# A change to a kernel

A Trainium2 kernel in raw Bass. Each change is traced through the code before it is run; then its result is given, and at the end why.

## The inputs

From the reference program:

~~~python
kernel_name = 'mk_macaron_d1_jaxref_r8_10a83b'
~~~

The reference program's inputs, by name, type and shape:

~~~text
L0_attn_x: float32 [16, 512, 128]
L0_attn_Wq: float32 [128, 128]
L0_attn_bq: float32 [128]
L0_attn_Wk: float32 [128, 128]
L0_attn_bk: float32 [128]
L0_attn_Wv: float32 [128, 128]
L0_attn_bv: float32 [128]
L0_attn_Wo: float32 [128, 128]
L0_attn_bo: float32 [128]
L0_attn_rel_emb: float32 [511, 8]
L0_ffn_ln_gamma: float32 [128]
L0_ffn_ln_beta: float32 [128]
L0_ffn_router_w: float32 [8, 128]
L0_ffn_gate_up_w: float32 [8, 768, 128]
L0_ffn_down_w: float32 [8, 128, 384]
L0_ffn_shared_gate_up_w: float32 [256, 128]
L0_ffn_shared_down_w: float32 [128, 128]
~~~

## The kernel

This version passes the check below. Parts that the changes do not touch are left out, as marked.

~~~python
from contextlib import ExitStack
import numpy as np
import concourse.bass as bass
from concourse import mybir
F32 = mybir.dt.float32
F32R = mybir.dt.float32r
BF16 = mybir.dt.bfloat16
I32 = mybir.dt.int32
U32 = mybir.dt.uint32
ALU = mybir.AluOpType
ACT = mybir.ActivationFunctionType
AX = mybir.AxisListType.X
P = 128
D = 128
B, L = 16, 512
TOK = B * L
NT = TOK // P
JT = L // P
NB = NT // JT
E, FF, SFF = 8, 384, 128
TOPK = 2
FC = FF // P
TR = 2 * P
REG = TOK + TR
ET = (TOPK * TOK) // TR + E
DX = D + 1
NPAD = (TR // P) * E
SPARE = NPAD + (TR // P) * (ET - (TOPK * TOK) // TR)
JP = 2 * JT
H, HD = 16, 8
MAXLEN = 256
LN_EPS = 1e-5
A8 = 8
NQ = L // A8
GT = 16
NG = NQ // GT
RELW = L + NQ - 1
KEYS32 = L // 32
REC = 3 * L
RING = 3
NPAIR = 3
BANKS = 2 * NPAIR
NS = 8
AHEAD = 2
VAT = (5, 13)
XT = 14
class Sems:
    def __init__(self, nc, ctx, prefix):
        self.nc, self.ctx, self.prefix, self.made = nc, ctx, prefix, {}
    def __call__(self, name):
        if name not in self.made:
            self.made[name] = self.ctx.enter_context(self.nc.semaphore(f"{self.prefix}_{name}"))
        return self.made[name]
def wait(eng, *pairs):
    pairs = [(s, v) for s, v in pairs if not (isinstance(v, int) and v <= 0)]
    for _, v in pairs:
        if not isinstance(v, int):
            eng.compute_val(v)
    for s, v in pairs:
        eng.wait_ge(s, v)
class Step:
    def __init__(self, lap, r):
        self.i, self.r = lap, r
    def n(self, off=0):
        return self.i * 4 + (self.r + off)
    def slot(self, off=0, ring=4):
        return (self.r + off) % ring
    def lap(self, off=0):
        return self.i + (self.r + off) // 4
    def pairs(self, off):
        return self.i * 2 + ((self.r + off) // 2 + 1)
    def pair(self, off):
        return (self.r + off) // 2 % 2
    def on(self, off, count):
        return not isinstance(self.i, int) or 0 <= self.n(off) < count
def run_steps(eng, first, last, loop_from, loop_to, emit):
    for s in range(first, loop_from):
        emit(Step(s // 4, s % 4))
    with eng.Fori(loop_from // 4, loop_to // 4) as i:
        for r in range(4):
            emit(Step(i, r))
    for s in range(loop_to, last):
        emit(Step(s // 4, s % 4))
class Chain:
    def __init__(self, eng, sem, base):
        self.eng, self.sem, self.base, self.k = eng, sem, base, 0
    def __call__(self, ins, hold=True):
        ins.then_inc(self.sem, 1)
        self.k += 1
        if hold:
            wait(self.eng, (self.sem, self.base + self.k))
def flat(ap):
    return ap.rearrange("p a b -> p (a b)")
def build(nc, T):
    with ExitStack() as top:
        def sb(ctx, name, shape, dt=F32):
            return ctx.enter_context(nc.sbuf_tensor(name, shape, dt))
        def ps(ctx, name, shape):
            return ctx.enter_context(nc.psum_tensor(name, shape, F32))
        def dram(name, shape):
            return nc.dram_tensor(name, shape, F32).ap()
        XR = sb(top, "residual", [P, NT, D])
# ... lines 103 to 113 left out
        K = dict(nc=nc, T=T, sb=sb, ps=ps, XR=XR, ident=ident, mhalf=mhalf, eps=eps, k1e=k1e, ke2=ke2, gam=gam, bet=bet, xd=xd, yd=yd,
                 rec=rec, otd=otd)
        with nc.semaphore("load_in") as s_in, nc.semaphore("load_c") as s_c, nc.Block() as block:
            @block.sync
            def _(sp):
                xv = T["x"].rearrange("(n p) d -> p n d", p=P)
                for q in range(4):
                    sp.dma_start(XR[:, 16 * q:16 * q + 16, :], xv[:, 16 * q:16 * q + 16, :]).then_inc(s_in, 16)
                sp.wait_ge(s_in, 64)
            @block.scalar
            def _(act):
                act.dma_start(ident[:], T["ident"]).then_inc(s_c, 16)
                act.dma_start(gam[:], T["gamma"]).then_inc(s_c, 16)
                act.dma_start(bet[:], T["beta"]).then_inc(s_c, 16)
                act.wait_ge(s_c, 48)
            @block.vector
            def _(dve):
                for dst, value in ((mhalf, -0.5), (eps, LN_EPS), (k1e, 1.0 + LN_EPS), (ke2, LN_EPS * LN_EPS)):
                    nc.vector.memset(dst[:], value)
        ffn(K, "f1", False)
        attention(K)
        ffn(K, "f2", True)
def ffn(K, tag, last):
    nc, sb = K["nc"], K["sb"]
    with ExitStack() as c:
        R = dict(
            DD=sb(c, tag + "_pdiff", [P, NT]),
# ... lines 141 to 152 left out
def dispatch(K, tag, R, add_attention):
    nc, T, sb, ps, XR, ident, gam, bet, mhalf, k1e, ke2, xd = (
        K[k] for k in ("nc", "T", "sb", "ps", "XR", "ident", "gam", "bet", "mhalf", "k1e", "ke2", "xd"))
    DD, run, Wh, Wl, Wd = (R[k] for k in ("DD", "run", "Wh", "Wl", "Wd"))
    tag = tag + "d"
    WCH = E * 2 * FF // NB
    with ExitStack() as c:
# ... lines 160 to 177 left out
        M = [sb(c, f"{tag}_M{q}", [P, JP, E], BF16) for q in range(2)]
# ... lines 179 to 186 left out
        psR = ps(c, tag + "_psR", [P, L])
# ... lines 188 to 195 left out
        S = Sems(nc, c, tag)
# ... lines 197 to 204 left out
        KA, KC, KD, KE = 8, JT, 18, 8
        NW = 10 + 2 * add_attention
        block = c.enter_context(nc.Block())
        @block.sync
        def _(sp):
            for dst, src in ((rT, "routerT"), (w8, "w8"), (erow, "erow"), (tri, "tri"), (ones, "ones"),
                             (sgT, "shG"), (suT, "shU"), (sdT, "shD")):
                sp.dma_start(dst[:], T[src]).then_inc(s_w, 16)
            sp.dma_start(run[:], T["erow"]).then_inc(s_w, 16)
            sp.dma_start(tid[:], T["tid"]).then_inc(s_w, 16)
            if add_attention:
                sp.dma_start(wo[:], T["WoT"]).then_inc(s_w, 16)
                sp.dma_start(bo[:], T["bo"]).then_inc(s_w, 16)
            sp.dma_start(Wf[:], T["WguT"]).then_inc(s_wf, 16)
            sp.dma_start(Wd[:], T["WdT"]).then_inc(s_wf, 16)
            if add_attention:
                def emit(st_):
                    if st_.on(0, NB):
                        wait(sp, (s_o, st_.n(-3)))
                        sp.dma_start(Os[st_.slot()][:], K["otd"][bass.ds(st_.n(), 1), :, :].rearrange(
                            "a p n -> (a p) n")).then_inc(s_os[st_.slot()], 16)
                run_steps(sp, 0, NB, 4, NB, emit)
            sp.wait_ge(s_wf, 32)
        @block.gpsimd
        def _(pool):
            tt = nc.gpsimd.tensor_tensor
            pool.wait_ge(s_w, 16 * NW)
            def emit(s):
                if s.on(0, NB):
                    wait(pool, (s_A, KA * s.n(1)))
                    tt(ve[:], mv[s.slot()][:, :, 1], k1e[:], ALU.mult).then_inc(s_rs, 1)
                    wait(pool, (s_rs, 3 * s.n() + 1))
                    tt(vf[:], ve[:], ke2[:], ALU.add).then_inc(s_rs, 1)
                    wait(pool, (s_rs, 3 * s.n() + 2), (s_C, KC * s.n(-3)))
                    tt(rs[s.slot()][:], vf[:], mhalf[:], ALU.pow).then_inc(s_rs, 1)
                if s.on(-3, NB):
                    wait(pool, (s_nb, s.n(-2)), (s_id, TOPK * s.n(-2)), (s_E, KE * s.pairs(-3)))
                if s.on(-2, NB):
                    wait(pool, (s_C, KC * s.n(-1)))
                    for k in range(TOPK):
                        nc.gpsimd.tensor_copy(n0[k][s.slot(-2)][:, :, D].bitcast(U32),
                                              tid[:, k, bass.ds(JT * s.n(-2), JT)]).then_inc(s_id, 1)
                if s.on(-3, NB):
                    q = s.slot(-3)
                    for j in range(JT):
                        for k in range(TOPK):
                            at = s.slot(-3, 2) * JT + j
                            pool.indirect_dma_start(
                                xd, bass.IndirectOffsetOnAxis(idx[s.pair(-3)][:, k, at:at + 1], 0),
                                n0[k][q][:, j, :], None).then_inc(s_sc[q], 16)
            run_steps(pool, 0, NB + 3, 4, NB, emit)
            for q in range(4):
                pool.wait_ge(s_sc[q], 16 * TOPK * JT * (NB // 4))
        @block.vector
        def _(dve):
# ... lines 260 to 263 left out
            def bc(col):
                return col.unsqueeze(2).broadcast_to([P, JP, E])
            w8b = w8[:].unsqueeze(1).broadcast_to([P, JP, E])
            def emit(s):
                route = s.r % 2 == 1 and s.on(-3, NB)
                if add_attention and s.on(0, NB):
                    x = XR[:, bass.ds(JT * s.n(), JT), :]
                    wait(dve, (s_o, s.n(1)))
                    tt(x, x, psE[:], ALU.add).then_inc(s_oa, 1)
                    wait(dve, (s_oa, s.n(1)))
# ... lines 274 to 302 left out
                if s.on(-2, NB):
                    wait(dve, (s_sg, s.n(-1)), (s_dn, s.n(-3)))
                    tt(h[s.slot(-2, 2)][:], psU[:], sg[s.slot(-2, 2)][:], ALU.mult).then_inc(s_h, 1)
                if route:
                    m1 = v[:, 3, :]
# ... lines 308 to 311 left out
                    def pick(m, out):
                        ch(nc.vector.reduce_max(m, pr[:], AX))
                        ch(tt(eq[:], pr[:], bc(m), ALU.is_equal))
                        ch(tt(eq[:], eq[:], w8b, ALU.mult))
                        ch(nc.vector.reduce_max(v[:, 5, :], eq[:], AX))
                        ch(tt(out, eq[:], bc(v[:, 5, :]), ALU.is_equal))
# ... lines 318 to 324 left out
                if s.on(-3, NB):
                    x = XR[:, bass.ds(JT * s.n(-3), JT), :]
                    wait(dve, (s_dn, s.n(-2)))
                    nc.vector.scalar_tensor_tensor(out=x, in0=psY[:], scalar=0.5, in1=x,
                                                   op0=ALU.mult, op1=ALU.add).then_inc(s_add, 1)
                if route:
                    ce = Chain(dve, s_E, KE * (s.pairs(-3) - 1))
# ... lines 332 to 342 left out
        def _(act):
            act.wait_ge(s_wf, 32)
            def emit(s):
                if s.r % 2 == 1 and s.on(-3, NB):
                    wait(act, (s_D, KD * (s.pairs(-3) - 1) + 2))
                    nc.scalar.activation(ez[:], z[:], ACT.Exp).then_inc(s_ex, 1)
                if s.on(-1, NB):
                    q = s.slot(-1, 2)
                    wait(act, (s_tp, s.n()), (s_gu, s.n(-2)))
                    nc.scalar.activation(nT[q][:], psT[:], ACT.Identity, bias=bet[:], scale=gam[:]).then_inc(s_nT, 1)
                    q4 = s.slot(-1)
                    wait(act, (s_C, KC * s.n()))
                    nc.scalar.activation(n0[1][q4][:, :, 0:D], n0[0][q4][:, :, 0:D], ACT.Copy).then_inc(s_nb, 1)
                if s.on(-1, NB):
                    wait(act, (s_gu, s.n()), (s_h, s.n(-2)))
                    nc.scalar.activation(sg[q][:], psG[:], ACT.Silu).then_inc(s_sg, 1)
                if s.on(0, NB):
                    w = bass.ds(WCH * s.n(), WCH)
                    nc.scalar.activation(Wh[:, w], Wf[:, w], ACT.Copy).then_inc(s_hi, 1)
            run_steps(act, 0, NB + 2, 4, NB, emit)
        @block.tensor
        def _(pe):
            pe.wait_ge(s_w, 16 * NW)
            pe.wait_ge(s_bf, 2)
            def emit(s):
                if s.on(-1, NB):
                    q4, q = s.slot(-1), s.slot(-1, 2)
                    wait(pe, (s_C, KC * s.n()), (s_nT, s.n(-1)))
                    for j in range(JT):
                        t = nc.tensor.transpose(psT[:, j * P:(j + 1) * P], n0[0][q4][:, j, 0:D], ident[:])
                    t.then_inc(s_tp, 1)
                    wait(pe, (s_nT, s.n()), (s_D, KD * (s.pairs(-1) - 2)))
                    for j in range(JT):
                        at = (q * JT + j) * E
                        t = nc.tensor.matmul(psL[s.pair(-1)][:, at:at + E], nT[q][:, j * P:(j + 1) * P], rT[:],
                                             start=True, stop=True)
                    t.then_inc(s_lg, 1)
                    wait(pe, (s_sg, s.n(-1)), (s_h, s.n(-1)))
                    nc.tensor.matmul(psG[:], sgT[:], nT[q][:], start=True, stop=True)
                    nc.tensor.matmul(psU[:], suT[:], nT[q][:], start=True, stop=True).then_inc(s_gu, 1)
                if s.on(-2, NB):
                    q = s.slot(-2, 2)
                    wait(pe, (s_h, s.n(-1)), (s_add, s.n(-2)))
                    for j in range(JT):
                        t = nc.tensor.matmul(psY[:, j, :], h[q][:, j * P:(j + 1) * P], sdT[:], start=True, stop=True)
                    t.then_inc(s_dn, 1)
                if s.r % 2 == 1 and s.on(-3, NB):
                    m = M[s.pair(-3)]
                    wait(pe, (s_D, KD * s.pairs(-3)), (s_E, KE * (s.pairs(-3) - 1)))
                    nc.tensor.matmul(psR[:, 0:JP * E], trib[:], flat(m[:]), start=True, stop=False,
                                     skip_group_check=True)
                    for j in range(JP):
                        r = nc.tensor.matmul(psR[:, (j + 1) * E:(JP + 1) * E], onesb[:],
                                             m[:, j:j + 1, :].broadcast_to([P, JP - j, E]), start=False,
                                             stop=j == JP - 1, skip_group_check=True)
                    r.then_inc(s_rk, 1)
                if add_attention and s.on(1, NB):
                    oproj(s, 1)
            def oproj(s, off):
                q = s.slot(off)
                wait(pe, (s_os[q], 16 * (s.lap(off) + 1)), (s_oa, s.n(off)))
                nc.tensor.matmul(psE[:], ones[0:1, :], bo[:].unsqueeze(1).broadcast_to([1, JT, D]), start=True,
                                 stop=False, skip_group_check=True)
                for j in range(JT):
                    t = nc.tensor.matmul(psE[:, j, :], Os[q][:, j * P:(j + 1) * P], wo[:], start=False,
                                         stop=j == JT - 1, skip_group_check=True)
                t.then_inc(s_o, 1)
            if add_attention:
                oproj(Step(0, 0), 0)
            run_steps(pe, 0, NB + 2, 8, NB - 4 * add_attention, emit)
def tile_map(K, tag, R):
    nc, T, sb, xd = (K[k] for k in ("nc", "T", "sb", "xd"))
    DD, G1, G2, run, tab = (R[k] for k in ("DD", "G1", "G2", "run", "tab"))
    tag = tag + "m"
    with ExitStack() as c:
        erow = sb(c, tag + "_erow", [P, E])
        part = sb(c, tag + "_part", [P, 1])
# ... lines 420 to 431 left out
        S = Sems(nc, c, tag)
# ... lines 433 to 435 left out
        def _(sp):
            for dst, src in ((erow, "erow"), (part, "part"), (lower, "lower"), (tau, "tau"), (sto, "spareto")):
                sp.dma_start(dst[:], T[src]).then_inc(s_w, 16)
            sp.wait_ge(s_sp, 2)
            sp.dma_start(xd[E * REG:, :].rearrange("(c p) d -> p c d", p=P), spare[:, NPAD:, :]).then_inc(s_x, 16)
            sp.wait_ge(s_x, 16)
        @block.scalar
        def _(act):
            nc.scalar.activation(e2[:], DD[:], ACT.Exp).then_inc(s_a, 1)
        @block.gpsimd
        def _(pool):
            nc.gpsimd.memset(spare[:], 0.0).then_inc(s_sp, 1)
            pool.wait_ge(s_sp, 2)
            pool.wait_ge(s_v, 2 * (TR // P))
            for g in range(TR // P):
                for e in range(E):
                    pool.indirect_dma_start(xd, bass.IndirectOffsetOnAxis(pad[:, g, e:e + 1], 0), spare[:, g * E + e, :],
                                            None                                            ).then_inc(s_p, 16)
            pool.wait_ge(s_p, 16 * E * (TR // P))
        @block.vector
        def _(dve):
            ch = Chain(dve, s_v, 0)
            tt, ts = nc.vector.tensor_tensor, nc.vector.tensor_scalar
            cnt, tf, incl = (a[:, k, :] for k in range(3))
            dve.wait_ge(s_w, 80)
            dve.wait_ge(s_sp, 1)
            nc.vector.tensor_copy(spare[:, :, D].bitcast(U32), sto[:]).then_inc(s_sp, 1)
            for g in range(TR // P):
                ch(ts(a[:, 5, :], run[:], part[:], float(g * P), ALU.add, ALU.add))
                ch(nc.vector.tensor_copy(pad[:, g, :], a[:, 5, :]))
            ch(tt(cnt, run[:], erow[:], ALU.subtract))
            ch(ts(ti[:, 0, :], cnt, float(TR - 1), None, ALU.add))
            ch(ts(ti[:, 1, :], ti[:, 0, :], TR.bit_length() - 1, None, ALU.logical_shift_right))
            ch(nc.vector.tensor_copy(tf, ti[:, 1, :]))
            ch(tt(m[:], lower[:], tf.unsqueeze(1).broadcast_to([P, E, E]), ALU.mult))
            ch(nc.vector.reduce_sum(incl, m[:], AX))
            dve.wait_ge(s_a, 1)
            ch(ts(sh[:], e2[:], 1.0, None, ALU.add))
            ch(nc.vector.reciprocal(G2[:], sh[:]))
            ch(ts(G1[:], G2[:], 0.5, None, ALU.mult))
            ch(tt(G2[:], G1[:], e2[:], ALU.mult))
            ex, nb, ok, t0, t1, t2 = (tv[:, k, :] for k in range(6))
            ch(tt(cm[:], tau[:].unsqueeze(2).broadcast_to([1, ET, E]),
                  incl[0:1, :].unsqueeze(1).broadcast_to([1, ET, E]), ALU.is_ge))
            ch(nc.vector.reduce_sum(ex, cm[:], AX))
            ch(tt(cm[:], cm[:], tf[0:1, :].unsqueeze(1).broadcast_to([1, ET, E]), ALU.mult))
            ch(nc.vector.reduce_sum(nb, cm[:], AX))
            ch(ts(ok, ex, float(E), None, ALU.is_lt))
            ch(tt(t0, ex, ok, ALU.mult))
            ch(nc.vector.tensor_copy(tab[:, 0, :], t0))
            ch(ts(t1, ex, float(REG // TR), None, ALU.mult))
            ch(tt(t2, tau[:], nb, ALU.subtract))
            ch(tt(t1, t1, t2, ALU.add))
            ch(ts(t0, tau[:], float(E * REG // TR - (TOPK * TOK) // TR), None, ALU.add))
            ch(tt(t1, t1, t0, ALU.subtract))
            ch(tt(t1, t1, ok, ALU.mult))
            ch(tt(t2, t1, t0, ALU.add))
            ch(nc.vector.tensor_copy(tab[:, 1, :], t2))
def experts(K, tag, R):
    nc, sb, ps, ident, gam, bet, xd, yd = (K[k] for k in ("nc", "sb", "ps", "ident", "gam", "bet", "xd", "yd"))
    tab, Wh, Wl, Wd = (R[k] for k in ("tab", "Wh", "Wl", "Wd"))
    tag = tag + "x"
    NS = TR // P
    with ExitStack() as c:
# ... lines 500 to 514 left out
        S = Sems(nc, c, tag)
# ... lines 516 to 520 left out
        LOOP = (4, ET - 4)
        def expert(eng, s, off):
            return eng.value_load(tab[0:1, 0, bass.ds(s.n(off), 1)], min_val=0, max_val=E - 1)
        @block.sync
        def _(sp):
            def load(s, off):
                q = s.slot(off)
                row = sp.value_load(tab[0:1, 1, bass.ds(s.n(off), 1)], min_val=0, max_val=(E * REG + (SPARE - NPAD) * P) // TR - 1)
                wait(sp, (s_tx, s.n(off - 3)), (s_to, s.n(off - 3)))
                sp.dma_start(Xs[q][:], xd[bass.ds(row * TR, TR), :].rearrange("(g p) d -> p g d", p=P)
                             ).then_inc(s_ld[q], 16)
            for k in range(2):
                load(Step(0, k), 0)
            def emit(s):
                if s.on(2, ET):
                    load(s, 2)
            run_steps(sp, 0, ET, *LOOP, emit)
        @block.gpsimd
        def _(pool):
            nc.gpsimd.memset(none[:], 0).then_inc(s_no, 1)
            pool.wait_ge(s_no, 1)
            def emit(s):
                if s.on(-2, ET):
                    wait(pool, (s_to, s.n(-1)), (s_y, s.n(-1)))
                if s.on(0, ET):
                    q = s.slot()
                    wait(pool, (s_ld[q], 16 * (s.lap() + 1)), (s_st[q], 16 * NS * s.lap()))
                    col = Xs[q][:, :, D].bitcast(U32)
                    nc.gpsimd.tensor_tensor(to[q][:], col, none[:], ALU.add).then_inc(s_to, 1)
                if s.on(-2, ET):
                    q = s.slot(-2)
                    for g in range(NS):
                        pool.indirect_dma_start(yd, bass.IndirectOffsetOnAxis(to[q][:, g:g + 1], 0), Ys[q][:, g, :],
                                                None).then_inc(s_st[q], 16)
            run_steps(pool, 0, ET + 2, 4, ET, emit)
            for q in range(4):
                pool.wait_ge(s_st[q], 16 * NS * (ET // 4))
        @block.tensor
        def _(pe):
            def tx(s, off):
                q = s.slot(off)
                wait(pe, (s_ld[q], 16 * (s.lap(off) + 1)), (s_xf, s.n(off)))
                for g in range(NS):
                    m = nc.tensor.transpose(psX[:, g, :], Xs[q][:, g, 0:D], ident[:])
                m.then_inc(s_tx, 1)
            tx(Step(0, 0), 0)
            def emit(s):
                if s.on(1, ET):
                    tx(s, 1)
                if s.on(0, ET):
                    q = s.slot(0, 2)
                    wait(pe, (s_hl, 3 * s.n(1)))
                    for k in range(FC):
                        for at, (bank, half) in ((k * P, gate_at[k]), (FF + k * P, up_at[k])):
                            dst = psGU[q][bank][:, half, :]
                            wh, wl = (w[:, at:at + P] for w in (Th[q], Tl[q]))
                            nc.tensor.matmul(dst, wh, Xh[q][:], start=True, stop=False)
                            nc.tensor.matmul(dst, wh, Xl[q][:], start=False, stop=False)
                            m = nc.tensor.matmul(dst, wl, Xh[q][:], start=False, stop=True)
                    m.then_inc(s_gu, 1)
                if s.on(-1, ET):
                    q = s.slot(-1, 2)
                    e = expert(pe, s, -1)
                    wait(pe, (s_h, 2 * s.n()), (s_y, s.n(-1)))
                    for k in range(FC):
                        w = Wd[:, bass.ds(e * FC + k, 1), :].rearrange("p o n -> p (o n)")
                        for g in range(NS):
                            m = nc.tensor.matmul(psY[:, g, :], h[q][:, k, g * P:(g + 1) * P], w,
                                                 start=k == 0 and g == 0, stop=k == FC - 1 and g == NS - 1,
                                                 skip_group_check=True)
                    m.then_inc(s_dn, 1)
            run_steps(pe, 0, ET + 1, *LOOP, emit)
        @block.scalar
        def _(act):
            def xf(s, off):
                wait(act, (s_tx, s.n(off + 1)), (s_hl, 3 * s.n(off - 1)))
                nc.scalar.activation(Xf[s.slot(off, 2)][:], flat(psX[:]), ACT.Identity, bias=bet[:], scale=gam[:]
                                     ).then_inc(s_xf, 1)
            def weights(s, off):
                e = expert(act, s, off)
                nc.scalar.activation(Tl[s.slot(off, 2)][:], Wl[:, bass.ds(e * (2 * FF), 2 * FF)].bitcast(F32),
                                     ACT.Copy).then_inc(s_wl, 1)
            for k in range(2):
                weights(Step(0, k), 0)
            xf(Step(0, 0), 0)
            def emit(s):
                if s.on(1, ET):
                    xf(s, 1)
                if s.on(0, ET):
                    q = s.slot(0, 2)
                    wait(act, (s_gu, s.n(1)), (s_h, 2 * s.n(-1)))
                    nc.scalar.activation(sg[q][:, 0:2, :], psGU[q][0][:], ACT.Silu).then_inc(s_sg, 1)
                    nc.scalar.activation(sg[q][:, 2, :], psGU[q][1][:, 0, :], ACT.Silu).then_inc(s_sg, 1)
                if s.on(2, ET):
                    weights(s, 2)
            run_steps(act, 0, ET, *LOOP, emit)
        @block.vector
        def _(dve):
            def hilo(s, off):
                q = s.slot(off, 2)
                e = expert(dve, s, off)
                wait(dve, (s_xf, s.n(off + 1)), (s_gu, s.n(off - 1)))
                nc.vector.tensor_copy(Xh[q][:], Xf[q][:]).then_inc(s_hl, 1)
                nc.vector.tensor_copy(Th[q][:], Wh[:, bass.ds(e * (2 * FF), 2 * FF)].bitcast(F32)).then_inc(s_hl, 1)
                wait(dve, (s_hl, 3 * s.n(off) + 1))
                nc.vector.tensor_tensor(Xl[q][:], Xf[q][:], Xh[q][:].bitcast(F32), ALU.subtract).then_inc(s_hl, 1)
            hilo(Step(0, 0), 0)
            def emit(s):
                if s.on(-2, ET):
                    q4 = s.slot(-2)
                    wait(dve, (s_dn, s.n(-1)), (s_st[q4], 16 * NS * s.lap(-2)))
                    nc.vector.tensor_copy(Ys[q4][:], psY[:]).then_inc(s_y, 1)
                if s.on(1, ET):
                    hilo(s, 1)
                if s.on(0, ET):
                    q = s.slot(0, 2)
                    wait(dve, (s_sg, 2 * s.n() + 1), (s_dn, s.n(-1)))
                    nc.vector.tensor_tensor(h[q][:, 0:2, :], psGU[q][2][:], sg[q][:, 0:2, :], ALU.mult
                                            ).then_inc(s_h, 1)
                    wait(dve, (s_sg, 2 * s.n(1)))
                    nc.vector.tensor_tensor(h[q][:, 2, :], psGU[q][1][:, 1, :], sg[q][:, 2, :], ALU.mult
                                            ).then_inc(s_h, 1)
            run_steps(dve, 0, ET + 2, 8, ET - 4, emit)
def combine(K, tag, R, last):
    nc, T, sb, ps, XR, ident, mhalf, eps, yd, rec = (
        K[k] for k in ("nc", "T", "sb", "ps", "XR", "ident", "mhalf", "eps", "yd", "rec"))
    G1, G2 = R["G1"], R["G2"]
    tag = tag + "c"
    with ExitStack() as c:
        Y = [sb(c, f"{tag}_Y{q}", [P, TOPK, JT, D]) for q in range(4)]
        S = Sems(nc, c, tag)
# ... lines 652 to 654 left out
        KC, KA = 2 * JT, 2 * JT
# ... lines 656 to 673 left out
        def _(sp):
            if not last:
                for dst, src in ((wq, "WqT"), (wk, "WkT"), (wv, "WvT"), (bq, "bq"), (bk, "bk"), (bv, "bv")):
                    sp.dma_start(dst[:], T[src]).then_inc(s_w, 16)
            yv = yd[0:TOPK * TOK, :].rearrange("(k n p) d -> p k n d", k=TOPK, p=P)
            def load(s, off):
                q = s.slot(off)
                wait(sp, (s_cb, KC * s.n(off - 3)))
                for k in range(TOPK):
                    sp.dma_start(Y[q][:, k, :, :], yv[:, k, bass.ds(JT * s.n(off), JT), :]).then_inc(s_ga[q], 16)
            for k in range(2):
                load(Step(0, k), 0)
            def emit(s):
                if s.on(2, NB):
                    load(s, 2)
                if last and s.on(-1, NB):
                    wait(sp, (s_cb, KC * s.n()))
                    ov = T["out"].rearrange("(n p) d -> p n d", p=P)[:, bass.ds(JT * s.n(-1), JT), :]
                    sp.dma_start(ov, XR[:, bass.ds(JT * s.n(-1), JT), :]).then_inc(s_st[s.slot(-1)], 16)
                if not last and s.on(-3, NB):
                    q, b = s.slot(-3), s.n(-3)
                    wait(sp, (s_f, 3 * s.n(-2)), (s_r, s.n(-2)))
                    sp.dma_start(rec[bass.ds(b, 1), :, :].rearrange("a p n -> (a p) n"), rc[q][:]
                                 ).then_inc(s_st[q], 16)
            run_steps(sp, 0, NB + 3, 4, NB - 4, emit)
            for q in range(4):
                sp.wait_ge(s_st[q], 16 * (NB // 4))
        @block.gpsimd
        def _(pool):
            if last:
                return
            def emit(s):
                if s.on(-1, NB):
                    q = s.slot(-1)
                    wait(pool, (s_A, KA * s.n()))
                    nc.gpsimd.tensor_tensor(ve[:], mv[q][:, :, 1], eps[:], ALU.add).then_inc(s_rs, 1)
                    wait(pool, (s_rs, 2 * s.n(-1) + 1), (s_C, JT * s.n(-3)))
                    nc.gpsimd.tensor_tensor(rs[q][:], ve[:], mhalf[:], ALU.pow).then_inc(s_rs, 1)
            run_steps(pool, 0, NB + 1, 4, NB, emit)
        @block.vector
        def _(dve):
            def emit(s):
                if s.on(-1, NB):
                    q = s.slot(-1)
                    wait(dve, (s_ga[q], 16 * TOPK * (s.lap(-1) + 1)))
                    for k, gate in ((0, G1), (1, G2)):
                        for j in range(JT):
                            t = JT * s.n(-1) + j
                            x = XR[:, bass.ds(t, 1), :].rearrange("p o d -> p (o d)")
                            nc.vector.scalar_tensor_tensor(out=x, in0=Y[q][:, k, j, :], scalar=gate[:, bass.ds(t, 1)],
                                                           in1=x, op0=ALU.mult, op1=ALU.add).then_inc(s_cb, 1)
                        wait(dve, (s_cb, KC * s.n(-1) + JT * (k + 1)))
                if last:
                    return
                if s.on(-1, NB):
                    wait(dve, (s_A, KA * s.n(-1)))
                if s.on(-2, NB):
                    q = s.slot(-2)
                    wait(dve, (s_rs, 2 * s.n(-1)), (s_tp, s.n(-3)))
                    for j in range(JT):
                        nc.vector.tensor_scalar(xn[s.slot(-2, 2)][:, j, :],
                                                flat(XR[:, bass.ds(JT * s.n(-2) + j, 1), :]),
                                                mv[q][:, j, 0:1], rs[q][:, j:j + 1], ALU.subtract, ALU.mult
                                                ).then_inc(s_C, 1)
                if s.on(-1, NB):
                    for j in range(JT):
                        nc.vector.bn_stats(st[:, j, :], flat(XR[:, bass.ds(JT * s.n(-1) + j, 1), :])).then_inc(s_A, 1)
                    wait(dve, (s_A, KA * s.n(-1) + JT))
                if s.on(-3, NB):
                    q, q2 = s.slot(-3), s.slot(-3, 2)
                    wait(dve, (s_f, 3 * s.n(-2)), (s_st[q], 16 * s.lap(-3)))
                    nc.vector.transpose(rc[q][:, 2 * L:3 * L], Vf[q2][:]).then_inc(s_r, 1)
                if s.on(-1, NB):
                    for j in range(JT):
                        nc.vector.bn_aggr(mv[s.slot(-1)][:, j, :], st[:, j, :]).then_inc(s_A, 1)
            run_steps(dve, 0, NB + 3, 8, NB, emit)
# ... lines 750 to 752 left out
        def _(act):
            act.wait_ge(s_w, 96)
            nc.scalar.activation(bks[:], bk[:], ACT.Copy, scale=isq).then_inc(s_bk, 1)
            act.wait_ge(s_bk, 1)
            def emit(s):
                if s.on(-2, NB):
                    q2 = s.slot(-2, 2)
                    wait(act, (s_tp, s.n(-1)), (s_mm, 3 * s.n(-2)))
                    nc.scalar.activation(xT[:], psT[:], ACT.Copy).then_inc(s_xT, 1)
                    q = s.slot(-2)
                    wait(act, (s_r, s.n(-3)), (s_st[q], 16 * s.lap(-2)))
                    r = rc[q]
                    for n, (dst, bias, scale) in enumerate(((r[:, 0:L], bq, 1.0), (r[:, L:2 * L], bks, isq),
                                                            (Vf[q2][:], bv, 1.0))):
                        wait(act, (s_mm, 3 * s.n(-2) + n + 1))
                        nc.scalar.activation(dst, psQ[n][:], ACT.Identity, bias=bias[:], scale=scale
                                             ).then_inc(s_f, 1)
            run_steps(act, 0, NB + 2, 4, NB, emit)
        @block.tensor
        def _(pe):
            pe.wait_ge(s_w, 96)
            def emit(s):
                if s.on(-2, NB):
                    wait(pe, (s_C, JT * s.n(-1)), (s_xT, s.n(-2)))
                    for j in range(JT):
                        m = nc.tensor.transpose(psT[:, j * P:(j + 1) * P], xn[s.slot(-2, 2)][:, j, :], ident[:])
                    m.then_inc(s_tp, 1)
                    wait(pe, (s_xT, s.n(-1)), (s_f, 3 * s.n(-2)))
                    for n, w in enumerate((wq, wk, wv)):
                        nc.tensor.matmul(psQ[n][:], w[:], xT[:], start=True, stop=True).then_inc(s_mm, 1)
            run_steps(pe, 0, NB + 2, 4, NB, emit)
def attention(K):
    nc, T, sb, ps, rec, otd = (K[k] for k in ("nc", "T", "sb", "ps", "rec", "otd"))
    with ExitStack() as c:
        R = sb(c, "rel_windows", [P, RELW])
        mask = sb(c, "mask_block", [P, A8])
        maskp = sb(c, "mask_query", [P, A8])
        sel = sb(c, "sum_select", [P, P])
        KT = [sb(c, f"keys{s}", [P, 2, L]) for s in range(RING)]
        QS = [sb(c, f"queries{s}", [P, 2, A8, NQ]) for s in range(RING)]
        VT = [sb(c, f"values{s}", [P, L]) for s in range(RING)]
        SQ = [sb(c, f"stat{s}", [P, 2, A8, A8]) for s in range(NS)]
        nmx = [sb(c, f"neg_max{s}", [P, 2]) for s in range(NPAIR)]
        Pr = [sb(c, f"probs{s}", [P, 2, L]) for s in range(NPAIR)]
        PT = [sb(c, f"probs_T{s}", [P, KEYS32, GT, 4, A8]) for s in range(2)]
        W = sb(c, "values_diag", [P, 4, KEYS32, 4, HD])
        rs = sb(c, "row_sum", [P, 2, GT])
        rr = sb(c, "row_recip", [P, 2, GT])
        X = sb(c, "recip_spread", [P, GT, A8])
        ri = sb(c, "recip_out", [P, GT, A8])
        OT = [sb(c, f"attn_out{s}", [P, A8, NQ]) for s in range(RING)]
        psS = [ps(c, f"ps_scores{s}", [P, 2, L]) for s in range(NPAIR)]
        psO = ps(c, "ps_out", [P, GT, A8])
        psR = ps(c, "ps_recip", [P, GT, A8])
        S = Sems(nc, c, "att")
        (s_cn, s_ex, s_qk, s_sc, s_mx, s_p, s_tr, s_wz, s_we, s_pv, s_rr, s_x, s_ri, s_o) = (
            S(x) for x in ("consts", "expanded", "qk", "scores", "max", "probs", "transposed", "wzero",
                           "wexp", "pv", "recip", "spread", "recip_out", "out"))
        s_ot = S("out_st")
        s_in = [S(f"qkv_in{s}") for s in range(RING)]
        NIN = 16 * (A8 + 3)
        block = c.enter_context(nc.Block())
        @block.sync
        def _(sp):
            for a in range(A8):
                p0 = 64 + a * HD
                off = L - 1 - (NQ - 1) - NQ * a
                sp.dma_start(R[p0:p0 + HD, :], T["relT"][:, off:off + RELW]).then_inc(s_cn, 16)
            for dst, src in ((mask, "maska"), (maskp, "maskp"), (sel, "sumsel")):
                sp.dma_start(dst[:], T[src]).then_inc(s_cn, 16)
            def load(b):
                q = b % RING
                def halves(at):
                    return rec[b, :, at:at + L].rearrange("(c p) n -> p c n", c=2)
                sp.dma_start(KT[q][0:64, :, :], halves(L)).then_inc(s_in[q], 16)
                sp.dma_start(QS[q][0:64, :, :, :].rearrange("p c a t -> p c (a t)"), halves(0)).then_inc(s_in[q], 16)
                for a in range(A8):
                    p0 = 64 + a * HD
                    src = rec[b, :, a * NQ:(a + 1) * NQ].rearrange("(h d) t -> d h t", d=HD)
                    sp.dma_start(QS[q][p0:p0 + HD, :, :, :].rearrange("p c h t -> p (c h) t"), src).then_inc(s_in[q], 16)
                sp.dma_start(VT[q][:], rec[b, :, 2 * L:3 * L]).then_inc(s_in[q], 16)
            for b in range(RING):
                load(b)
            for b in range(1, B + 1):
                q = (b - 1) % RING
                sp.wait_ge(s_o, b * NG)
                sp.dma_start(otd[b - 1], OT[q][:].rearrange("p a t -> p (a t)")).then_inc(s_ot, 16)
                sp.wait_ge(s_ot, 16 * b)
                if b + 2 < B:
                    sp.wait_ge(s_sc, b * NQ)
                    sp.wait_ge(s_ex, 2 * b * NQ)
                    sp.wait_ge(s_we, 4 * b)
                    load(b + 2)
        @block.gpsimd
        def _(pool):
            pool.wait_ge(s_cn, 16 * (A8 + 3))
            mh = mask[0:64, :].unsqueeze(2).broadcast_to([64, A8, A8]).unsqueeze(1).broadcast_to([64, 2, A8, A8])
            ma = mask[64:128, :].unsqueeze(1).broadcast_to([64, A8, A8]).unsqueeze(1).broadcast_to([64, 2, A8, A8])
            mq = maskp[:].unsqueeze(1).broadcast_to([P, GT, A8])
            def spread(G, built):
                pool.wait_ge(s_ex, 2 * built)
                pool.wait_ge(s_rr, G + 1)
                wait(pool, (s_pv, G))
                nc.gpsimd.tensor_tensor(X[:], rr[:, G % 2, :].unsqueeze(2).broadcast_to([P, GT, A8]), mq, ALU.mult
                                        ).then_inc(s_x, 1)
            for b in range(B):
                q = b % RING
                pool.wait_ge(s_in[q], NIN * (b // RING + 1))
                for t in range(NQ):
                    n = b * NQ + t
                    if n >= NS:
                        pool.wait_ge(s_sc, n - NS + 1)
                    qk = QS[q][0:64, :, :, t].unsqueeze(2).broadcast_to([64, 2, A8, A8])
                    nc.gpsimd.tensor_tensor(SQ[n % NS][0:64], qk, mh, ALU.mult).then_inc(s_ex, 1)
                    qr = QS[q][64:128, :, :, t].unsqueeze(3).broadcast_to([64, 2, A8, A8])
                    nc.gpsimd.tensor_tensor(SQ[n % NS][64:128], qr, ma, ALU.mult).then_inc(s_ex, 1)
                    G = n // GT - 1
                    if t % GT == XT and G >= 0:
                        spread(G, n + 1)
                        pool.wait_ge(s_x, G + 1)
            spread(B * NG - 1, B * NQ)
        @block.tensor
        def _(pe):
            pe.wait_ge(s_cn, 16 * (A8 + 3))
            def values(G, part):
                if part == 0:
                    pe.wait_ge(s_tr, (G + 1) * (GT // 2))
                    wait(pe, (s_o, G))
                    pe.wait_ge(s_we, 4 * (G // NG + 1))
                each = KEYS32 // len(VAT)
                for r in range(part * each, (part + 1) * each):
                    for hh in range(4):
                        nc.tensor.matmul(psO[32 * hh:32 * hh + 32, :, :].rearrange("p t a -> p (t a)"),
                                         W[:, hh, r, :, :].rearrange("p k d -> p (k d)"), PT[G % 2][:, r, :, hh, :],
                                         start=(r == 0), stop=(r == KEYS32 - 1))
                if part == len(VAT) - 1:
                    pe.wait_ge(s_x, G + 1)
                    nc.tensor.matmul(psR[:].rearrange("p t a -> p (t a)"), sel[:],
                                     X[:].rearrange("p t a -> p (t a)"), start=True, stop=True).then_inc(s_pv, 1)
            def keys_part(n, h):
                b, q = n // NQ, n // NQ % RING
                if h == 0:
                    if n % NQ == 0:
                        pe.wait_ge(s_in[q], NIN * (b // RING + 1))
                    pe.wait_ge(s_ex, 2 * (n + 1))
                    wait(pe, (s_p, n - BANKS + 1))
                out = psS[n // 2 % NPAIR][64 * h:64 * h + 64, n % 2, :]
                m = nc.tensor.matmul(out, SQ[n % NS][0:64, h, :, :].rearrange("p h a -> p (h a)"), KT[q][0:64, h, :],
                                     start=True, stop=False)
                if h == 1:
                    m.then_inc(s_qk, 1)
            def rel_part(n, h):
                w0 = NQ - 1 - n % NQ
                if h == 0:
                    pe.wait_ge(s_qk, n + 1)
                out = psS[n // 2 % NPAIR][64 * h:64 * h + 64, n % 2, :]
                m = nc.tensor.matmul(out, SQ[n % NS][64:128, h, :, :].rearrange("p h a -> p (h a)"),
                                     R[64:128, w0:w0 + L], start=False, stop=True)
                if h == 1:
                    m.then_inc(s_sc, 1)
            for n in range(AHEAD):
                for h in range(2):
                    keys_part(n, h)
            for n in range(B * NQ):
                for h in range(2):
                    if n + AHEAD < B * NQ:
                        keys_part(n + AHEAD, h)
                    rel_part(n, h)
                G = n // GT - 1
                if n % GT in VAT and G >= 0:
                    values(G, VAT.index(n % GT))
            for part in range(len(VAT)):
                values(B * NG - 1, part)
        @block.vector
        def _(dve):
            nc.vector.memset(W[:], 0.0).then_inc(s_wz, 1)
            def transpose(U):
                G, pair = U // (GT // 2), U % (GT // 2)
                dve.wait_ge(s_p, 2 * U + 2)
                if pair == 0:
                    wait(dve, (s_pv, G - 1))
                nc.vector.transpose(PT[G % 2][:, :, 2 * pair:2 * pair + 2, :, :].rearrange("p r i h a -> p r (i h a)"),
                                    Pr[U % NPAIR][:].rearrange("p i (r x) -> p r i x", x=32)).then_inc(s_tr, 1)
            def recip(G):
                dve.wait_ge(s_p, GT * (G + 1))
                nc.vector.reciprocal(rr[:, G % 2, :], rs[:, G % 2, :]).then_inc(s_rr, 1)
            def norm(G):
                b, g = G // NG, G % NG
                dve.wait_ge(s_ri, G + 1)
                nc.vector.tensor_tensor(OT[b % RING][:, :, g * GT:(g + 1) * GT].rearrange("p a t -> p t a"), psO[:],
                                        ri[:], ALU.mult).then_inc(s_o, 1)
            for U in range(B * NQ // 2):
                G, pair = U // (GT // 2) - 1, U % (GT // 2)
                dve.wait_ge(s_sc, 2 * U + 2)
                wait(dve, (s_p, 2 * U + 2 - BANKS))
                nc.vector.reduce_max(nmx[U % NPAIR][:], psS[U % NPAIR][:], AX, negate=True).then_inc(s_mx, 1)
                if U >= 1:
                    transpose(U - 1)
                if pair == 0 and G >= 0:
                    recip(G)
                if pair == GT // 2 - 1 and G >= 0:
                    norm(G)
            transpose(B * NQ // 2 - 1)
            recip(B * NG - 1)
            norm(B * NG - 1)
        @block.scalar
        def _(act):
            def spread_out(G):
                wait(act, (s_o, G))
                act.wait_ge(s_pv, G + 1)
                nc.scalar.activation(ri[:], psR[:], ACT.Copy).then_inc(s_ri, 1)
            for n in range(B * NQ):
                b, U, G, tt = n // NQ, n // 2, n // GT, n % GT
                s = U % NPAIR
                if n % 2 == 0:
                    act.wait_ge(s_mx, U + 1)
                    wait(act, (s_tr, U + 1 - NPAIR))
                if tt == 0:
                    wait(act, (s_rr, G - 1))
                nc.scalar.activation(Pr[s][:, n % 2, :], psS[s][:, n % 2, :], ACT.Exp, bias=nmx[s][:, n % 2:n % 2 + 1],
                                     accum_out=rs[:, G % 2, tt:tt + 1]).then_inc(s_p, 1)
                if tt == GT - 2 and G >= 1:
                    spread_out(G - 1)
                k = n % NQ - GT
                if 0 <= k < 4:
                    q = b % RING
                    act.wait_ge(s_wz, 1)
                    wait(act, (s_pv, b * NG))
                    act.wait_ge(s_in[q], NIN * (b // RING + 1))
                    p = slice(32 * k, 32 * k + 32)
                    src = VT[q][p, :].rearrange("p (r hh d) -> p hh r d", hh=4, d=HD)
                    nc.scalar.activation(W[p, :, :, k, :], src, ACT.Copy).then_inc(s_we, 1)
            spread_out(B * NG - 1)
_F = np.float32
def kernel(**inputs):
    import concourse.bacc as _bacc
    from concourse.bass_utils import run_bass_kernel_spmd as _run
    a = {k[3:]: np.asarray(v) for k, v in inputs.items()}
    gu, dn = a["ffn_gate_up_w"], a["ffn_down_w"]
    sgu, sdn = a["ffn_shared_gate_up_w"], a["ffn_shared_down_w"]
    rel = a["attn_rel_emb"]
    rel = np.concatenate([rel[MAXLEN - 1:], rel, np.repeat(rel[-1:], L - 1 - (MAXLEN - 1), axis=0)])
    arrays = {
        "x": a["attn_x"].reshape(TOK, D),
        "ident": np.eye(P, dtype=_F),
        "w8": np.broadcast_to(np.arange(E, 0, -1, dtype=_F), (P, E)),
        "maska": np.concatenate([np.kron(np.eye(A8, dtype=_F), np.ones((HD, 1), _F))] * 2),
        "maskp": np.tile(np.eye(A8, dtype=_F), (H, 1)),
        "sumsel": np.einsum("kK,hH,ad->khaHKd", np.eye(4, dtype=_F), np.eye(4, dtype=_F), np.ones((A8, HD), _F)).reshape(P, P),
        "gamma": a["ffn_ln_gamma"].reshape(D, 1),
        "beta": a["ffn_ln_beta"].reshape(D, 1),
        "routerT": a["ffn_router_w"].T,
        "erow": np.broadcast_to(np.arange(E, dtype=_F) * _F(REG), (P, E)),
        "tri": np.triu(np.ones((P, P), _F), 1),
        "ones": np.ones((P, P), _F),
        "part": np.arange(P, dtype=_F).reshape(P, 1),
        "tid": np.arange(TOPK * TOK, dtype=np.uint32).reshape(TOPK, NT, P).transpose(2, 0, 1),
        "spareto": (TOPK * TOK + np.arange(SPARE * P, dtype=np.uint32)).reshape(SPARE, P).T,
        "lower": np.broadcast_to(np.tril(np.ones((E, E), _F)), (P, E, E)),
        "tau": np.arange(ET, dtype=_F).reshape(1, ET),
        "shG": sgu[:SFF].T, "shU": sgu[SFF:].T, "shD": sdn.T,
        "WguT": gu.reshape(E * 2 * FF, D).T,
        "WdT": dn.transpose(0, 2, 1).reshape(E * FC, P, D).transpose(1, 0, 2),
        "WqT": a["attn_Wq"].T, "WkT": a["attn_Wk"].T, "WvT": a["attn_Wv"].T,
        "bq": a["attn_bq"].reshape(D, 1), "bk": a["attn_bk"].reshape(D, 1), "bv": a["attn_bv"].reshape(D, 1),
        "WoT": a["attn_Wo"].T.reshape(4, 4, HD, D).transpose(1, 0, 2, 3).reshape(D, D),
        "bo": a["attn_bo"].reshape(1, D),
        "relT": rel.T,
    }
    arrays = {f"in_{k}": np.ascontiguousarray(v) for k, v in arrays.items()}
    nc = _bacc.Bacc("TRN2", target_bir_lowering=False, num_devices=1)
    T = {k[3:]: nc.dram_tensor(k, v.shape, U32 if v.dtype == np.uint32 else F32, kind="ExternalInput").ap()
         for k, v in arrays.items()}
    T["out"] = nc.dram_tensor("out", (TOK, D), F32, kind="ExternalOutput").ap()
    build(nc, T)
    r = _run(nc, [arrays], core_ids=[0])
    return r.results[0]["out"].reshape(B, L, D)
~~~

## The check

Each version is built for the chip and then run in the instruction-level simulator with its race detector on. The run must end, and the outputs must be finite and agree with the reference within bounds. A version can fail by a data race, a semaphore race, a deadlock, NaN or inf, wrong values, a read of memory that it has not written, or a refusal by the build. The simulator fills memory that was never written with NaN and refuses most reads of bytes that still belong to an earlier tile. The race detector takes semaphore waits and drains, with what follows from them, as order. Queue order serves between TensorE's matmuls and transposes, except in the row-tile case below; on another engine it does not order a compute instruction's write after an earlier compute instruction's read, whatever the distance. It also counts as data races, when nothing orders them, two engines on one PSUM bank and 32-partition quadrant, reads included; two matmuls from different row tiles of one tiling mode into one bank and quadrant; and two Pool instructions in which different Q7 cores both read or both write the same 16 partitions, the cores being counted from each operand's start partition. A wait on an engine's compute instruction covers its earlier compute instructions. Most reads of SBUF or PSUM bytes last written under another tensor's name are refused, padding included.

## Change 1, to the kernel above

~~~diff
--- before.py
+++ after.py
@@ -42,8 +42,9 @@
 BANKS = 2 * NPAIR
 NS = 8
 AHEAD = 2
-VAT = (5, 13)
+VAT = (5, 9, 13, 17)
 XT = 14
+NORM = (VAT[-1] - GT) // 2 + 2
 class Sems:
     def __init__(self, nc, ctx, prefix):
         self.nc, self.ctx, self.prefix, self.made = nc, ctx, prefix, {}
@@ -795,15 +796,15 @@
         nmx = [sb(c, f"neg_max{s}", [P, 2]) for s in range(NPAIR)]
         Pr = [sb(c, f"probs{s}", [P, 2, L]) for s in range(NPAIR)]
         PT = [sb(c, f"probs_T{s}", [P, KEYS32, GT, 4, A8]) for s in range(2)]
-        W = sb(c, "values_diag", [P, 4, KEYS32, 4, HD])
+        W = [sb(c, f"values_diag{s}", [P, 4, KEYS32, 4, HD]) for s in range(2)]
         rs = sb(c, "row_sum", [P, 2, GT])
         rr = sb(c, "row_recip", [P, 2, GT])
-        X = sb(c, "recip_spread", [P, GT, A8])
+        X = [sb(c, f"recip_spread{s}", [P, GT, A8]) for s in range(2)]
         ri = sb(c, "recip_out", [P, GT, A8])
         OT = [sb(c, f"attn_out{s}", [P, A8, NQ]) for s in range(RING)]
         psS = [ps(c, f"ps_scores{s}", [P, 2, L]) for s in range(NPAIR)]
-        psO = ps(c, "ps_out", [P, GT, A8])
-        psR = ps(c, "ps_recip", [P, GT, A8])
+        psO = ps(c, "ps_out", [P, 2, GT, A8])
+        psR = ps(c, "ps_recip", [P, 2, GT, A8])
         S = Sems(nc, c, "att")
         (s_cn, s_ex, s_qk, s_sc, s_mx, s_p, s_tr, s_wz, s_we, s_pv, s_rr, s_x, s_ri, s_o) = (
             S(x) for x in ("consts", "expanded", "qk", "scores", "max", "probs", "transposed", "wzero",
@@ -852,8 +853,8 @@
             def spread(G, built):
                 pool.wait_ge(s_ex, 2 * built)
                 pool.wait_ge(s_rr, G + 1)
-                wait(pool, (s_pv, G))
-                nc.gpsimd.tensor_tensor(X[:], rr[:, G % 2, :].unsqueeze(2).broadcast_to([P, GT, A8]), mq, ALU.mult
+                wait(pool, (s_pv, G - 1))
+                nc.gpsimd.tensor_tensor(X[G % 2][:], rr[:, G % 2, :].unsqueeze(2).broadcast_to([P, GT, A8]), mq, ALU.mult
                                         ).then_inc(s_x, 1)
             for b in range(B):
                 q = b % RING
@@ -877,18 +878,22 @@
             def values(G, part):
                 if part == 0:
                     pe.wait_ge(s_tr, (G + 1) * (GT // 2))
-                    wait(pe, (s_o, G))
+                    wait(pe, (s_o, G - 1))
                     pe.wait_ge(s_we, 4 * (G // NG + 1))
                 each = KEYS32 // len(VAT)
+                w = W[G // NG % 2]
                 for r in range(part * each, (part + 1) * each):
                     for hh in range(4):
-                        nc.tensor.matmul(psO[32 * hh:32 * hh + 32, :, :].rearrange("p t a -> p (t a)"),
-                                         W[:, hh, r, :, :].rearrange("p k d -> p (k d)"), PT[G % 2][:, r, :, hh, :],
+                        nc.tensor.matmul(psO[32 * hh:32 * hh + 32, G % 2, :, :].rearrange("p t a -> p (t a)"),
+                                         w[:, hh, r, :, :].rearrange("p k d -> p (k d)"), PT[G % 2][:, r, :, hh, :],
                                          start=(r == 0), stop=(r == KEYS32 - 1))
                 if part == len(VAT) - 1:
                     pe.wait_ge(s_x, G + 1)
-                    nc.tensor.matmul(psR[:].rearrange("p t a -> p (t a)"), sel[:],
-                                     X[:].rearrange("p t a -> p (t a)"), start=True, stop=True).then_inc(s_pv, 1)
+                    for hh in range(4):
+                        m = nc.tensor.matmul(psR[32 * hh:32 * hh + 32, G % 2, :, :].rearrange("p t a -> p (t a)"),
+                                             sel[:, 32 * hh:32 * hh + 32],
+                                             X[G % 2][:].rearrange("p t a -> p (t a)"), start=True, stop=True)
+                    m.then_inc(s_pv, 1)
             def keys_part(n, h):
                 b, q = n // NQ, n // NQ % RING
                 if h == 0:
@@ -918,14 +923,17 @@
                     if n + AHEAD < B * NQ:
                         keys_part(n + AHEAD, h)
                     rel_part(n, h)
-                G = n // GT - 1
-                if n % GT in VAT and G >= 0:
-                    values(G, VAT.index(n % GT))
-            for part in range(len(VAT)):
-                values(B * NG - 1, part)
+                for part, at in enumerate(VAT):
+                    if (n - at) % GT == 0 and (n - at) // GT >= 1:
+                        values((n - at) // GT - 1, part)
+            for G in range(B * NG - 2, B * NG):
+                for part, at in enumerate(VAT):
+                    if (G + 1) * GT + at >= B * NQ:
+                        values(G, part)
         @block.vector
         def _(dve):
-            nc.vector.memset(W[:], 0.0).then_inc(s_wz, 1)
+            for w in W:
+                nc.vector.memset(w[:], 0.0).then_inc(s_wz, 1)
             def transpose(U):
                 G, pair = U // (GT // 2), U % (GT // 2)
                 dve.wait_ge(s_p, 2 * U + 2)
@@ -939,7 +947,7 @@
             def norm(G):
                 b, g = G // NG, G % NG
                 dve.wait_ge(s_ri, G + 1)
-                nc.vector.tensor_tensor(OT[b % RING][:, :, g * GT:(g + 1) * GT].rearrange("p a t -> p t a"), psO[:],
+                nc.vector.tensor_tensor(OT[b % RING][:, :, g * GT:(g + 1) * GT].rearrange("p a t -> p t a"), psO[:, G % 2, :, :],
                                         ri[:], ALU.mult).then_inc(s_o, 1)
             for U in range(B * NQ // 2):
                 G, pair = U // (GT // 2) - 1, U % (GT // 2)
@@ -950,17 +958,18 @@
                     transpose(U - 1)
                 if pair == 0 and G >= 0:
                     recip(G)
-                if pair == GT // 2 - 1 and G >= 0:
-                    norm(G)
+                if pair == NORM and G >= 1:
+                    norm(G - 1)
             transpose(B * NQ // 2 - 1)
             recip(B * NG - 1)
+            norm(B * NG - 2)
             norm(B * NG - 1)
         @block.scalar
         def _(act):
             def spread_out(G):
                 wait(act, (s_o, G))
                 act.wait_ge(s_pv, G + 1)
-                nc.scalar.activation(ri[:], psR[:], ACT.Copy).then_inc(s_ri, 1)
+                nc.scalar.activation(ri[:], psR[:, G % 2, :, :], ACT.Copy).then_inc(s_ri, 1)
             for n in range(B * NQ):
                 b, U, G, tt = n // NQ, n // 2, n // GT, n % GT
                 s = U % NPAIR
@@ -971,17 +980,18 @@
                     wait(act, (s_rr, G - 1))
                 nc.scalar.activation(Pr[s][:, n % 2, :], psS[s][:, n % 2, :], ACT.Exp, bias=nmx[s][:, n % 2:n % 2 + 1],
                                      accum_out=rs[:, G % 2, tt:tt + 1]).then_inc(s_p, 1)
-                if tt == GT - 2 and G >= 1:
-                    spread_out(G - 1)
-                k = n % NQ - GT
+                if tt == 2 * NORM - 2 and G >= 2:
+                    spread_out(G - 2)
+                k = n % NQ
                 if 0 <= k < 4:
                     q = b % RING
-                    act.wait_ge(s_wz, 1)
-                    wait(act, (s_pv, b * NG))
+                    act.wait_ge(s_wz, 2)
+                    wait(act, (s_pv, (b - 1) * NG))
                     act.wait_ge(s_in[q], NIN * (b // RING + 1))
                     p = slice(32 * k, 32 * k + 32)
                     src = VT[q][p, :].rearrange("p (r hh d) -> p hh r d", hh=4, d=HD)
-                    nc.scalar.activation(W[p, :, :, k, :], src, ACT.Copy).then_inc(s_we, 1)
+                    nc.scalar.activation(W[b % 2][p, :, :, k, :], src, ACT.Copy).then_inc(s_we, 1)
+            spread_out(B * NG - 2)
             spread_out(B * NG - 1)
 _F = np.float32
 def kernel(**inputs):
~~~

### Trace

1. Hunks in order.
- Constants: `VAT = (5, 9, 13, 17)`, so `each = 16 // 4 = 4`; `NORM = (17 - 16) // 2 + 2 = 2`.
- Allocation: `W` and `X` become pairs in SBUF; `psO` and `psR` become `[P, 2, GT, A8]`.
- Pool `spread`: waits `s_pv >= G - 1`, writes `X[G % 2]`.
- PE `values`: waits `s_o >= G - 1`, reads `W[G // NG % 2]`, writes `psO[..., G % 2]`; the `psR` matmul becomes four 32-partition matmuls into half `G % 2`, `s_pv` on the last.
- PE loop: part `p` of group G issues at `n = 16(G+1) + VAT[p]`, plus a new tail.
- DVE: two memsets on `s_wz`; `norm` reads `psO[:, G % 2]` and moves to `pair == 2` as `norm(G - 1)`; the tail gains `norm(62)`.
- ACT: `spread_out` reads `psR[:, G % 2]` and moves to `tt == 2` as `spread_out(G - 2)`; the W copies move to `k = n % NQ`, wait `s_wz >= 2` and `s_pv >= (b - 1) * NG`, write `W[b % 2]`; the tail gains `spread_out(62)`.

2. Sizes. NQ = 64, GT = 16, NG = 4, 64 groups, 1024 steps of n. `psO` is 2·16·8·4 = 1024 bytes per partition, 512 per half; `psR` is the same. The Trainium skill, "PSUM — Partial Sum Buffer", gives 2 KiB banks, 8 per partition. `psS` takes 3 × 4096 bytes, which is 6 banks. Two banks remain for two tensors. The helper `ps` allocates one tensor of 1024 bytes, so both halves of `psO` lie in one 2 KiB bank if the tensor starts on a bank boundary. With `psS` filling six whole banks first, `psO` starts on a bank boundary. The lines left out of `build` (103 to 113) are not assessed. SBUF grows by 8 KiB for `W` and 512 bytes for `X`, which is small.

3. Issue positions. values(G): parts at n = 16G+21, 16G+25, 16G+29, 16G+33. For G = 0 these are 21, 25, 29, 33; for G = 1, 37, 41, 45, 49. Parts of different groups do not interleave, so `start=(r == 0)` of group G+1 comes after the last part of G, and the bank-wide bit clear leaves data untouched. Tail: for G = 62, 1008 + at >= 1024 only for at = 17, so part 3. For G = 63, all four parts. In the loop, part 3 of G = 62 would need n = 1025, so nothing is doubled. `s_pv` ends at 64.

4. DVE and ACT positions. In the DVE loop the variable is `U // 8 - 1`; `norm(g)` issues at U = 8(g+2)+2 = 8g+18. For g = 0, U = 18. For g = 61, U = 506, the last in the loop; the tail covers 62 and 63. ACT: `spread_out(g)` follows exp n = 16(g+2)+2 = 16g+34. For g = 61, n = 1010; the tail covers 62 and 63. Counts of `s_o` and `s_ri` reach 64.

5. Deadlock for g = 0? `spread_out(0)` after exp 34 needs `s_pv >= 1`, from PE after `rel_part(33)`. PE before that issues `keys_part(35)`, needing `s_p >= 30` and `s_ex >= 72`. Part 3 needs `s_x >= 1`: Pool `spread(0)` at n = 30 needs `s_rr >= 1`, from `recip(0)` at U = 8. All are earlier. Exp 34 needs `s_mx >= 18` (U = 17), issued before `norm(0)` at U = 18. `norm(0)` follows `reduce_max` for U = 18, which needs `s_sc >= 38`; that comes from `rel_part(37)`, issued before `values(1, 0)`. `keys_part(39)` needs `s_p >= 34`, met by exp 33. `transpose(17)` needs `s_p >= 36`: exp 35 sits after `spread_out(0)`, which needs only `s_pv >= 1`. `transpose` with pair 0 for G = 2 (U = 16) waits `s_pv >= 1` and issues at loop U = 17, after `reduce_max(17)`. PE reaches n = 33 part 3 without `s_mx >= 19`. `values(1, 0)` needs `s_tr >= 16`, given at loop U = 16. No cycle turns up on these trips.

6. Batch boundary. Pool `spread(G)` at n = 16G+30 waits `s_pv >= G - 1`, long met. W copies for b at n = 64b..64b+3 wait `s_pv >= 4(b-1)`, meaning values up to G = 4b-5, the last reader of `W[b % 2]` from batch b-2. That closes the write after read. `s_in[q]` for b ≥ 3: `load(b)` follows `sp.wait_ge(s_o, (b-2)*4)`, met by `norm(4b-9)` at U = 32b-54, well before batch b starts at U = 32b. `s_wz >= 2` covers both memsets, so every byte of both W tiles is written before the first read.

7. `X[G % 2]`: written after `s_pv >= G - 1`, which covers the `psR` matmul of G-2, the previous reader. Read after `s_x >= G + 1`. Ordered both ways.

8. `psO`: does anything order `norm(g)` against the matmuls of values(g+1)? `norm(g)` on DVE reads `psO[:, g % 2]` on all 128 partitions. values(g+1) writes the other half of the same bank, in all four quadrants through `hh`. Its first part waits `wait(pe, (s_o, G - 1))`, which for G = g+1 is `s_o >= g`: `norm(g-1)` only. For g = 0, G = 1, the value is 0 and `wait` drops it. Its other waits are `s_tr >= 16`, produced at loop U = 16, before `norm(0)` at U = 18, and `s_we`. So the PE write at n = 37 is not after the DVE read.

9. The reverse order: is `norm(0)` after values(1, 0)? `norm(0)` waits `s_ri >= 1`, which follows `s_pv >= 1`, the end of values(0). DVE's latest wait on PE is `s_sc >= 38`, raised by `rel_part(37, 1)`, which PE issues before `values(1, 0)`. Nothing DVE has waited on covers those matmuls. The two accesses are unordered and are released by nearly the same event. The same skill page states that two engines on one bank and quadrant collide even at disjoint columns, and the check counts this as a data race. It arises at g = 0 and again for every later group.

10. `psR`: ACT reads half g after exp 16g+34; PE writes the other half at n = 16g+49. PE's `keys_part(51)` for g = 0 waits `s_p >= 46`, raised by exp 45, later on ACT than `spread_out(0)`; a wait on an engine's compute instruction covers its earlier compute instructions. Closed inside the loop. In the tail, values(63, 3) follows `s_x >= 64`, `s_tr >= 512` and `s_o >= 62`, none of which covers `spread_out(62)`, so a second unordered pair exists at the very end. If `psR` were packed into `psO`'s bank, ACT's read at n = 34 would add further conflicts, not fewer.

11. Legality. The four `psR` matmuls use `sel[:, 32*hh:32*hh+32]` as a [128, 32] stationary operand with outputs at partitions 0, 32, 64, 96: column tiles on separate quadrants, 128 columns each, within one bank. `ri`: `spread_out(G)` waits `s_o >= G`, after `norm(G-1)`. `OT` reuse: `norm(4b)` follows `load(b)`-dependent scores, and that load follows the store of b-3 on SP.

12. Weighing. No deadlock or build refusal was found. The first fault is the unordered pair in steps 8 and 9: DVE's read of `psO` half 0 in `norm(0)` and PE's writes to half 1 in `values(1, 0)`, one bank, same quadrants, present on every schedule. The tail pair on `psR` comes much later. The forecast is a data race by PSUM bank conflict.

Verdict before the run: it fails with a data race (chance of passing: 4 in 100).

### Result

The version failed with a data race.

~~~text
PsumBankConflict: PSUM bank conflict (core 0): DVE READ(ps_out) and the earlier PE WRITE(ps_out) both use PSUM bank 6, partitions 0-31, and nothing orders them: the earlier instruction is PE instruction #2517 and engine DVE is only synchronized with PE instructions through #2504.
Prior Instruction I-9503 :  PE Matmult out=[dt.float32@ps_out_set+128:[[256, 32], [1, 128]]] in=[dt.float32@probs_T1_set+1536:[[8192, 128], [32, 16], [1, 8]], dt.float32@values_diag0_set+96:[[2048, 128], [1, 32]]] start_tensor_calc=False stop_tensor_calc=False tile_size=(128, 32) tile_position=(0, 0) 
Current Instruction I-21033 : DVE TensorTensor wait:S[att_recip_out]>=1 out=[dt.float32@attn_out0_set:[[512, 128], [1, 16], [64, 8]]] in=[dt.float32@ps_out_set:[[256, 128], [1, 128]], dt.float32@recip_out_set:[[128, 128], [1, 128]]] op=AluOpType.mult  update:S[att_out]++1
~~~

## Trying a fix

Steps 8 and 9 found this fault. PE #2517 writes `ps_out` at +128, half 1, from `probs_T1`: `values(1, 0)`. `norm(0)`, waiting `att_recip_out` >= 1, reads half 0 in bank 6; DVE covers PE only through #2504. Step 10's tail pair on `psR` needs the same cure.

~~~diff
--- before.py
+++ after.py
@@ -804,6 +804,5 @@
         OT = [sb(c, f"attn_out{s}", [P, A8, NQ]) for s in range(RING)]
         psS = [ps(c, f"ps_scores{s}", [P, 2, L]) for s in range(NPAIR)]
-        psO = ps(c, "ps_out", [P, 2, GT, A8])
-        psR = ps(c, "ps_recip", [P, 2, GT, A8])
+        psB = [ps(c, f"ps_out_recip{s}", [P, 4, GT, A8]) for s in range(2)]
         S = Sems(nc, c, "att")
         (s_cn, s_ex, s_qk, s_sc, s_mx, s_p, s_tr, s_wz, s_we, s_pv, s_rr, s_x, s_ri, s_o) = (
@@ -885,5 +884,5 @@
                 for r in range(part * each, (part + 1) * each):
                     for hh in range(4):
-                        nc.tensor.matmul(psO[32 * hh:32 * hh + 32, G % 2, :, :].rearrange("p t a -> p (t a)"),
+                        nc.tensor.matmul(psB[G % 2][32 * hh:32 * hh + 32, 0, :, :].rearrange("p t a -> p (t a)"),
                                          w[:, hh, r, :, :].rearrange("p k d -> p (k d)"), PT[G % 2][:, r, :, hh, :],
                                          start=(r == 0), stop=(r == KEYS32 - 1))
@@ -891,5 +890,5 @@
                     pe.wait_ge(s_x, G + 1)
                     for hh in range(4):
-                        m = nc.tensor.matmul(psR[32 * hh:32 * hh + 32, G % 2, :, :].rearrange("p t a -> p (t a)"),
+                        m = nc.tensor.matmul(psB[G % 2][32 * hh:32 * hh + 32, 1, :, :].rearrange("p t a -> p (t a)"),
                                              sel[:, 32 * hh:32 * hh + 32],
                                              X[G % 2][:].rearrange("p t a -> p (t a)"), start=True, stop=True)
@@ -948,5 +947,5 @@
                 b, g = G // NG, G % NG
                 dve.wait_ge(s_ri, G + 1)
-                nc.vector.tensor_tensor(OT[b % RING][:, :, g * GT:(g + 1) * GT].rearrange("p a t -> p t a"), psO[:, G % 2, :, :],
+                nc.vector.tensor_tensor(OT[b % RING][:, :, g * GT:(g + 1) * GT].rearrange("p a t -> p t a"), psB[G % 2][:, 0, :, :],
                                         ri[:], ALU.mult).then_inc(s_o, 1)
             for U in range(B * NQ // 2):
@@ -970,5 +969,5 @@
                 wait(act, (s_o, G))
                 act.wait_ge(s_pv, G + 1)
-                nc.scalar.activation(ri[:], psR[:, G % 2, :, :], ACT.Copy).then_inc(s_ri, 1)
+                nc.scalar.activation(ri[:], psB[G % 2][:, 1, :, :], ACT.Copy).then_inc(s_ri, 1)
             for n in range(B * NQ):
                 b, U, G, tt = n // NQ, n // 2, n // GT, n % GT
~~~

Each parity gets a whole bank for its sums and reciprocals, so neighbouring groups never share one. Within a bank, `s_pv`, `s_ri` and `s_o >= G - 1` order PE, ACT, DVE and the next PE write. The reciprocal matmuls clear bits only after the sums are complete. `psS` plus two full banks fills PSUM's eight exactly; the remaining risks are allocation and a fault hidden behind the first. Chance of passing: 90 in 100.

The patched version passed the check.

The run confirms that one bank per parity removes the conflict; the patched version was not run on a chip. The patch cures the fault and leaves every wait of the change as it was, so no overlap is given up. It gives up the separate tensors for sums and reciprocals and leaves half of each bank unused. The tail pair on `psR` is mended too, though no run tested it alone.

## Why change 1 failed

The deciding rule is stated in the check and in the Trainium skill, "PSUM — Partial Sum Buffer": two engines on one bank and quadrant conflict even at disjoint columns. Before the change, `wait(pe, (s_o, G))` held a group's first matmul behind the previous group's `norm`.

A run on a chip would be harmed whenever the two accesses overlap: that page reports a collision error and mostly wrong reads.

The trace in hindsight. Steps 8 and 9 decided it. Step 9 overstates with "again for every later group": it holds through g = 62, since group 63 has no successor writing the other half. Step 2 rested on an assumption about placement, with allocations in `build` left out; the message settles it for `ps_out` by naming bank 6. Step 10's tail pair holds by the code if both halves of `psR` lie in one bank, which no message names, and no run reported it; in the patched version the two accesses are in different tensors.

To carry over. When a change double-buffers a PSUM tensor and loosens the reuse wait by one group, compute whether the two slots share a 2 KiB bank and quadrant. If they do, the loosened wait no longer orders the reader of one slot against the matmuls into the other, and the two race unless another wait orders them, as `s_p` did for `psR` inside the loop in step 10.
